# A change to a kernel

A Trainium2 kernel in raw Bass. Each change is traced through the code before it is run; then its result is given, and at the end why.

## The inputs

From the reference program:

~~~python
kernel_name = 'mk_gnn_preln_d1_gnn_r32_bf7e59'
~~~

The reference program's inputs, by name, type and shape:

~~~text
x: float32 [3125, 128]
src: int32 [103125]
dst: int32 [103125]
L0_gnn_Wq: float32 [2, 128, 128]
L0_gnn_bq: float32 [2, 128]
L0_gnn_Wk: float32 [2, 128, 128]
L0_gnn_bk: float32 [2, 128]
L0_gnn_Wv: float32 [2, 128, 128]
L0_gnn_bv: float32 [2, 128]
L0_gnn_Wo: float32 [2, 128, 128]
L0_gnn_bo: float32 [2, 128]
L0_gnn_Wpos: float32 [2, 128, 128]
L0_gnn_bpos: float32 [2, 128]
L0_gnn_Wdeg: float32 [2, 1, 128]
L0_gnn_bdeg: float32 [2, 128]
L0_gnn_ln1_g: float32 [2, 128]
L0_gnn_ln1_b: float32 [2, 128]
L0_gnn_ln2_g: float32 [2, 128]
L0_gnn_ln2_b: float32 [2, 128]
L0_gnn_W1: float32 [2, 128, 512]
L0_gnn_b1: float32 [2, 512]
L0_gnn_W2: float32 [2, 512, 128]
L0_gnn_b2: float32 [2, 128]
~~~

## The kernel

This version passes the check below. Parts that the changes do not touch are left out, as marked.

~~~python
from contextlib import ExitStack
import numpy as np
import concourse.bass as bass
from concourse import mybir
F32 = mybir.dt.float32
BF16 = mybir.dt.bfloat16
I32 = mybir.dt.int32
U32 = mybir.dt.uint32
U8 = mybir.dt.uint8
ALU = mybir.AluOpType
ACT = mybir.ActivationFunctionType
AX = mybir.AxisListType.X
ENG = mybir.EngineType
P = 128
N, D, H, L, FF = 3125, 128, 8, 2, 512
HD = D // H
E = 103125
BLOCKS = -(-N // P)
NP = BLOCKS * P
TAIL = N - (BLOCKS - 1) * P
TILES = -(-E // P)
G = 4
RING = 8
OH = 8
OHT = 4
SEAMS = BLOCKS - 1
SEAM_GROUPS = SEAMS // G
MAIN_GROUPS = -(-(TILES - SEAMS) // G)
GROUPS = SEAM_GROUPS + MAIN_GROUPS
MAIN = MAIN_GROUPS * G
TILES_P = SEAMS + MAIN
HOTS = 2 * SEAM_GROUPS + MAIN_GROUPS
ROW_END, ROW_BEGIN, ROW_MAIN = 0, 32, 32 + SEAMS
SC = -(-(ROW_MAIN + MAIN) // P)
TC = -(-TILES_P // P)
BODY = 4
BODIES = HOTS // BODY
REL_BUFS = 3
FC = FF // P
COUNT_CONSTS = 2
HIST_CONSTS = 3
STEP_CONSTS = 12
CONSTS = 26
KV = 2 * D
AGG = D + H
LO = 64
HI = NP // LO
PAIR = 2
RANKED = BLOCKS - 1
CHUNK_SIZES = (3, 3, 3, 3, 3, 3, 3, 2, 2)
CHUNKS = [(sum(CHUNK_SIZES[:c]), size) for c, size in enumerate(CHUNK_SIZES)]
NCH = len(CHUNKS)
CB = max(CHUNK_SIZES)
def ready(c):
    last = CHUNKS[c][0] + CHUNKS[c][1]
    return GROUPS if last == BLOCKS else SEAM_GROUPS - (-(last * (MAIN - 2) // RANKED) // G)
READY = [ready(c) for c in range(NCH)]
BASE = [r + 1 for r in READY]
HT = 52
HSTEPS = -(-TILES // HT)
HP = HT // PAIR
HE = HSTEPS * HT
W_POS, W_QKV, W_O, W_1, W_2 = 0, D, 4 * D, 5 * D, 5 * D + FF
W_COLS = W_2 + FC * D
V_G1, V_B1, V_G2, V_B2, V_POS, V_DEG, V_FF = range(W_COLS, W_COLS + 7)
V_WDEG = V_FF + FC
V_ROWS = V_WDEG + 1
R_QKV, R_O, R_2, RC = 0, 3, 4, 5
W_ALL = V_ROWS + RC
PARTS = 3
X_LOADS, X_BLOCKS = 5, 5
NAT = [(b, min(4, BLOCKS - b)) for b in range(0, BLOCKS, 4)]
NATS = len(NAT)
KV_PAIRS = [(b, min(2, BLOCKS - b)) for b in range(0, BLOCKS, 2)]
KV_EARLY = 4
KV_ORDER = [k for i in range(KV_EARLY) for k in (i, KV_EARLY + i)] + list(range(2 * KV_EARLY, len(KV_PAIRS)))
HALVES = [(0, 12), (12, BLOCKS)]
ROW_GROUPS = [19 + 17 * i for i in range(11)]
ROWS_A_SLOT = 8
ROW_SLOTS = -(-P // ROWS_A_SLOT)
ROW_TILE = G - 1
DVE_NORM, DVE_O, DVE_LN2, DVE_Y, DVE_LN1, DVE_QKV, DVE_SCORES, DVE_LOOP = 0, 2, 4, 9, 11, 13, 15, 17
PE_OUT, PE_O, PE_LN2, PE_FF, PE_Y, PE_LN1, PE_QKV = 1, 2, 5, 6, 8, 12, 13
ACT_OUT, ACT_STD2, ACT_LN2, ACT_FF, ACT_STD1, ACT_LN1, ACT_Q, ACT_LOOP = 1, 3, 5, 6, 10, 12, 15, 16
SP_OUT, SP_TABLE = 10, 15
SP_LOOP1, DVE_LOOP1_SCORES, ACT_LOOP1, DVE_LOOP1 = -6, 0, 0, 2
def loop1_slot(c):
    return 24 + 7 * c
SLOTS = BASE[-1] + DVE_LOOP + 1
LATE = NCH - 2
LATE_DVE = {DVE_LN2: -5, DVE_Y: 1, DVE_LN1: 5, DVE_QKV: 12, DVE_SCORES: 13, DVE_LOOP: 15}
LATE_PE = {PE_LN2: -4, PE_FF: -3, PE_FF + 1: -2, PE_Y: -1, PE_LN1: 5, PE_QKV: 9}
LATE_ACT = {ACT_STD2: -6, ACT_LN2: -4, ACT_FF: -3, ACT_FF + 1: -2, ACT_STD1: 2, ACT_LN1: 5, ACT_Q: 13, ACT_LOOP: 14}
LATE_SP = {SP_OUT: 6, SP_TABLE: 13}
DVE_NEXT, ACT_NEXT = 6, (12, 16)
def parts_at(s, late):
    for c in range(NCH) if s < GROUPS else reversed(range(NCH)):
        at = s - BASE[c]
        if c == LATE:
            moved = [part for part, slot in late.items() if BASE[-1] + slot == s]
            at = moved[0] if moved else -1 if at in late else at
        yield c, at
def step_of(n):
    return n // GROUPS, n % GROUPS
def gathers(n):
    return min(G, TILES - n % GROUPS * G)
def by_rows(n):
    return n % GROUPS in ROW_GROUPS
def pool_gathers(n):
    return gathers(n) - by_rows(n)
def row_turn(n):
    l, g = step_of(n)
    return l * len(ROW_GROUPS) + ROW_GROUPS.index(g)
def is_seam(n):
    return n % GROUPS < SEAM_GROUPS
def row_of(n, at_begin=False):
    g = n % GROUPS
    if g < SEAM_GROUPS:
        return (ROW_BEGIN if at_begin else ROW_END) + g * G
    return ROW_MAIN + (g - SEAM_GROUPS) * G
def hots(n):
    l, g = step_of(n)
    return range(l * HOTS + 2 * g, l * HOTS + 2 * g + 2) if g < SEAM_GROUPS else range(l * HOTS + SEAM_GROUPS + g, l * HOTS + SEAM_GROUPS + g + 1)
def group_of(m):
    l, h = divmod(m, HOTS)
    return l * GROUPS + (h // 2 if h < 2 * SEAM_GROUPS else h - SEAM_GROUPS)
def sums(n):
    return G + 1 if is_seam(n) else gathers(n)
def sums_by(n):
    return sum(sums(k) for k in range(n))
def landed(n):
    return 16 * sum(pool_gathers(k) for k in range(n % RING, n + 1, RING))
def blocks_by(c):
    return CHUNKS[c][0] + CHUNKS[c][1]
def turn_numbers():
    turns, used = {}, [0] * 8
    def use(phase, c, what, k):
        turns[phase, c, what] = (k, used[k])
        used[k] += 1
    use(0, 0, "posT", 1)
    use(0, 0, "bias", 4)
    use(0, 0, "u", 3)
    use(0, 0, "fold", 7)
    use(0, 0, "rankT", 1)
    for k in (2, 3, 0, 1):
        use(0, k, "rows", (5, 7)[k % 2])
    for c in range(NATS):
        use(0, c, "T", (6, 7)[c % 2])
    use(0, 0, "biasT", 5)
    use(0, 0, "wide", 5)
    for i in range(len(KV_PAIRS)):
        use(0, i, "kv", (3, 1, 4, 6, 7, 5)[i % 6])
    for c in range(NATS):
        use(0, c, "q", (1, 4, 5, 6, 7, 3)[c % 6])
    for l in range(1, L):
        use(0, l, "u", 4)
        use(0, l, "fold", 5)
    for phase in range(1, L + 1):
        for s in range(SLOTS):
            for c in range(NCH):
                a, b = (4, 6) if c == NCH - 1 else (3, 1) if c == NCH - 2 else (1, 3)
                at = s - BASE[c]
                if at == PE_OUT:
                    use(phase, c, "out", a)
                elif at == PE_O:
                    use(phase, c, "o", b)
                elif at == PE_LN2:
                    use(phase, c, "ln2", a)
                elif at in (PE_FF, PE_FF + 1):
                    use(phase, c, f"f{2 * (at - PE_FF)}", 5 if c == NCH - 1 and at > PE_FF else b)
                    use(phase, c, f"f{2 * (at - PE_FF) + 1}", 7 if c == NCH - 1 and at > PE_FF else a)
                elif at == PE_Y:
                    use(phase, c, "y", b)
                if phase < L:
                    if at == PE_LN1:
                        use(phase, c, "ln1", a)
                    elif at == PE_QKV and c == NCH - 1:
                        use(phase, c, "p0", 5)
                        use(phase, c, "p1", 7)
                        use(phase, c, "pq", b)
                    elif at == PE_QKV:
                        use(phase, c, "p0", a)
                        use(phase, c, "p1", b)
                    elif at == PE_QKV + 1 and CHUNKS[c][1] == 3:
                        use(phase, c, "p2", a)
    return turns
TURN = turn_numbers()
def build(nc, x_in, src_flat, src_tiles, dst_tiles, dst_last, weights, out):
    with ExitStack() as ctx:
        def sb(name, shape, dt=F32):
            return ctx.enter_context(nc.sbuf_tensor(name, shape, dt))
        def sem(name):
            return ctx.enter_context(nc.semaphore(name))
        bank = [ctx.enter_context(nc.psum_tensor(f"bank{i}", [P, 512], F32)) for i in range(8)]
        kv_table = [nc.dram_tensor(f"kv_table{l}", [NP, KV], F32, kind="Internal").ap() for l in range(L)]
        rel_table = nc.dram_tensor("rel_table", [SC * P, P], BF16, kind="Internal").ap()
        iota_free = sb("iota_free", [P, P])
        ones = sb("ones", [P, P])
        ones3 = sb("ones3", [PARTS, P], BF16)
        ident = sb("ident", [P, P])
        eps = sb("eps", [P, 1])
        minus_p = sb("minus_p", [P, 1])
        plus_p = sb("plus_p", [P, 1])
        zeros = sb("zeros", [P, G * H])
        valid = sb("valid", [P, BLOCKS])
        w = [sb(f"w{l}", [P, W_ALL]) for l in range(L)]
        bias_col = sb("bias_col", [P, L, RC])
        bias_bf = sb("bias_bf", [P, PARTS, L, RC], BF16)
        bias_f = sb("bias_f", [P, PARTS * L * RC])
        bias_parts = sb("bias_parts", [PARTS * L * RC, D], BF16)
        bias3 = sb("bias3", [PARTS, L * RC, D], BF16)
        u_deg = sb("u_deg", [P, L, 3 * D])
        kv_bias = sb("kv_bias", [P, KV])
        pos_bias = sb("pos_bias", [P, L])
        x = sb("x", [P, BLOCKS, D])
        xn = sb("xn", [P, 2, CB, D])
        xnT = sb("xnT", [P, 2, CB * P])
        qkv = sb("qkv", [P, 2, CB, 3 * D])
        hT = sb("hT", [P, FC, CB * P])
        q = sb("q", [P, BLOCKS, D])
        agg = sb("agg", [P, BLOCKS, AGG])
        loops = sb("loops", [P, BLOCKS, AGG])
        loop_kv = sb("loop_kv", [P, 2, CB, KV])
        x_nat = sb("x_nat", [P, BLOCKS, D])
        stats = sb("stats", [P, BLOCKS, 6])
        mv = sb("mv", [P, BLOCKS, 2])
        std = sb("std", [P, BLOCKS])
        rstd = sb("rstd", [P, BLOCKS])
        shift = sb("shift", [P, BLOCKS])
        x_sums = sb("x_sums", [P, 2, BLOCKS])
        loop_att = sb("loop_att", [P, BLOCKS * H])
        loop_nan = sb("loop_nan", [P, BLOCKS * H], U8)
        rsum = sb("rsum", [P, BLOCKS, H])
        rel = sb("rel", [P, SC * P])
        srcidx = sb("srcidx", [P, SC * P], U32)
        rankrow = sb("rankrow", [1, SC * P], I32)
        relT = sb("relT", [P, REL_BUFS, BODY, G * P], BF16)
        apart = sb("apart", [P, G * P], BF16)
        kvr = sb("kvr", [P, RING, G, KV])
        kv_rows = sb("kv_rows", [P, 2, KV])
        row_src = sb("row_src", [1, len(ROW_GROUPS), P], I32)
        onehot = sb("onehot", [P, OH, G, P])
        onehotT = sb("onehotT", [P, OHT, G, P])
        prod = sb("prod", [P, G, D])
        att = sb("att", [P, 2, G * H])
        attc = sb("attc", [P, 2, G * H])
        attnan = sb("attnan", [P, 2, G * H], U8)
        msg = sb("msg", [P, 2, G, AGG])
        last_i = sb("last_i", [P, TC], I32)
        last_f = sb("last_f", [P, TC])
        thr = sb("thr", [P, BLOCKS - 1])
        count = sb("count", [P, BLOCKS - 1])
        first = sb("first", [P, BLOCKS + 1])
        number = sb("number", [P, BLOCKS])
        pinned = sb("pinned", [P, BLOCKS])
        size = sb("size", [P, BLOCKS])
        key = sb("key", [P, BLOCKS])
        keydiag = sb("keydiag", [BLOCKS, BLOCKS])
        keycol = sb("keycol", [BLOCKS, 1])
        sizecol = sb("sizecol", [BLOCKS, 1])
        larger = sb("larger", [BLOCKS, 2, BLOCKS])
        after = sb("after", [BLOCKS, 1])
        backward = sb("backward", [BLOCKS, BLOCKS])
        placed = sb("placed", [BLOCKS, BLOCKS])
        begin = sb("begin", [P, BLOCKS])
        end = sb("end", [P, BLOCKS])
        ahead = sb("ahead", [P, BLOCKS])
        seam_of = sb("seam_of", [P, 2, BLOCKS])
        seam_tile = sb("seam_tile", [P, 2, BLOCKS])
        main_no = sb("main_no", [P, SC])
        permrow = sb("permrow", [1, BLOCKS], I32)
        stepno = sb("stepno", [P, SC])
        steprank = sb("steprank", [P, SC])
        stepblock = sb("stepblock", [P, SC])
        block128 = sb("block128", [P, SC])
        tile_f = sb("tile_f", [P, SC])
        tileno = sb("tileno", [P, SC], U32)
        rankT = sb("rankT", [SC, P], I32)
        blockrank = sb("blockrank", [1, BLOCKS], I32)
        deg = sb("deg", [P, 2, BLOCKS])
        degsq = sb("degsq", [P, BLOCKS])
        degsum = sb("degsum", [P, 1])
        degstd = sb("degstd", [P, 1])
        spare = onehot[:].rearrange("p o g c -> p (o g c)")
        below = spare[:, 0:(BLOCKS - 1) * TC].rearrange("p (b c) -> p b c", c=TC)
        ended, inside = (spare[:, P + k * SC * BLOCKS:P + (k + 1) * SC * BLOCKS].rearrange("p (c b) -> p c b", b=BLOCKS) for k in (1, 2))
        blockno = spare[0:BLOCKS, 6 * P:7 * P]
        src_nat = qkv[:].rearrange("p u b c -> p (u b c)")[:, 0:HE].bitcast(I32)
        spare = agg[:].rearrange("p b c -> p (b c)")
        low_i = spare[:, 0:HE].bitcast(I32)
        high_i = spare[:, HE:2 * HE].bitcast(I32)
        xn_nat = spare[:, 0:NP].rearrange("p (b c) -> p b c", c=D)
        spare = loops[:].rearrange("p b c -> p (b c)")
        xnT_nat = spare[:, 0:NP]
        x_raw = spare[:, 0:NP].rearrange("p (b c) -> p b c", c=D)
        x0 = x_nat
        spare = q[:].rearrange("p b c -> p (b c)")
        low, high = (spare[:, k * HE // 2:(k + 1) * HE // 2].bitcast(BF16) for k in range(2))
        spare = spare[:, HE:HE + 2 * SC * P]
        step_dst, step_src = (spare[:, k * SC * P:(k + 1) * SC * P].bitcast(I32) for k in range(2))
        spare = onehotT[:].rearrange("p u j e -> p (u j e)")
        step_dst_f, step_src_f = (spare[:, k * SC * P:(k + 1) * SC * P] for k in range(2))
        spare = kvr[:].rearrange("p r g c -> p (r g c)")
        kv_rest = spare[:, LO + (HI + LO) * HT:]
        spare = spare.bitcast(BF16)
        digit = spare[:, 0:2 * LO].rearrange("p (n e) -> p n e", e=2)
        spare = spare[:, 2 * LO:]
        oh_high = spare[:, 0:2 * HI * HT].rearrange("p (u q n e) -> p u q n e", u=2, q=HP, e=2)
        oh_low = spare[:, 2 * HI * HT:2 * (HI + LO) * HT].rearrange("p (u q n e) -> p u q n e", u=2, q=HP, e=2)
        rel_bf = prod[:].rearrange("p j d -> p (j d)")[:, 0:SC * P // 2].bitcast(BF16)
        spare = hT[:].rearrange("p f c -> p (f c)")
        wposT = spare[:, 0:L * D].rearrange("p (l c) -> p l c", l=L)
        wdeg_wide = spare[:, L * D:2 * L * D].rearrange("p (l c) -> p l c", l=L)
        counts = spare[:, 4 * D:4 * D + HI]
        halves = spare[:, 5 * D:5 * D + 3 * LO]
        degT = xn[0:BLOCKS, 0, 0, :]
        kv_nat = [(0, 16, onehot[:].rearrange("p o g c -> p (o g c)")), (16, 24, kv_rest), (24, BLOCKS, xn[:, 1, :, :].rearrange("p b c -> p (b c)"))]
        q_nat = qkv[:].rearrange("p u b c -> p u (b c)")[:, :, 0:G * D].rearrange("p u (b c) -> p u b c", c=D)
        s_x = [sem(f"s_x_in{k}") for k in range(X_LOADS)]
        s_last = sem("s_last")
        s_src = sem("s_src")
        s_w = [sem(f"s_w{l}") for l in range(L)]
# ... lines 323 to 413 left out
        s_clip = sem("s_clip")
        s_attc = sem("s_attc")
        s_ex = sem("s_ex")
        s_den = sem("s_den")
# ... lines 418 to 420 left out
        def blocks_of(t, c):
            b0, nb = CHUNKS[c]
            return t[:, b0:b0 + nb, :]
        def bank_blocks(phase, c, what):
            return bank[TURN[phase, c, what][0]][:, 0:CHUNKS[c][1] * D].rearrange("p (b c) -> p b c", c=D)
        def bank_cols(phase, c, what):
            return bank[TURN[phase, c, what][0]][:, 0:CHUNKS[c][1] * P]
        def full(phase, c, what):
            k, before = TURN[phase, c, what]
            return s_full[k], before + 1
        def read(phase, c, what):
            k, before = TURN[phase, c, what]
            return s_read[k], before + 1
        def buffer(phase, c):
            return (phase * NCH + c) % 2
        def stored(phase, c):
            return 16 * sum(CHUNKS[k][1] for p in range(1, phase + 1) for k in range(NCH)
                            if buffer(p, k) == buffer(phase, c) and (p, k) <= (phase, c))
        def kv_of(b0, nb):
            at = [(first_b, t) for first_b, end_b, t in kv_nat if first_b <= b0 and b0 + nb <= end_b]
            first_b, t = at[0]
            return t[:, (b0 - first_b) * KV:(b0 - first_b + nb) * KV].rearrange("p (b c) -> p b c", c=KV)
        def moved(c):
            return 16 * sum(NAT[k][1] for k in range(c % 2, c + 1, 2))
        def turn_no(phase, c):
            return (phase - 1) * NCH + c + 1
        def last_p(c):
            return "pq" if c == NCH - 1 else f"p{CHUNKS[c][1] - 1}"
        def sum_ps(n, j):
            each = -(-sums(n) // 2)
            return bank[4 + 2 * (n % 2) + j // each][:, j % each * AGG:(j % each + 1) * AGG]
# ... lines 452 to 459 left out
        def by_block(t, n, size_of=BLOCKS):
            return t.unsqueeze(1).broadcast_to([P, n, size_of])
        def read_block_ranks(engine, b0, nb):
            return nc.values_load_multi_w_load_instructions(blockrank[0:1, b0:b0 + nb], engines=(engine,), min_val=0, max_val=BLOCKS - 1,
                                                            skip_runtime_bounds_check_because="how many blocks have fewer steps")[1]
        def read_ranks(engine, n):
            if is_seam(n):
                return read_block_ranks(engine, n % GROUPS * G, sums(n))
            return nc.values_load_multi_w_load_instructions(rankrow[0:1, row_of(n):row_of(n) + G], engines=(engine,), min_val=0, max_val=BLOCKS - 1,
                                                            skip_runtime_bounds_check_because="a count of the blocks whose steps have ended")[1]
        def read_perm(engine, b0, nb, top=BLOCKS - 1):
            return nc.values_load_multi_w_load_instructions(permrow[0:1, b0:b0 + nb], engines=(engine,), min_val=0, max_val=top,
                                                            skip_runtime_bounds_check_because="the number of the block that has a rank")[1]
# ... lines 473 to 539 left out
            def load_x0():
                sp.wait_ge(s_x_ranked, 16 * BLOCKS)
                for b0, nb in NAT:
                    for j, r in enumerate(read_block_ranks(ENG.SP, b0, nb)):
                        sp.dma_start(x0[:, bass.ds(r, 1), :], by_block[:, b0 + j:b0 + j + 1, :]).then_inc(s_x0, 16)
            def store_table(l, c):
                b0, nb = CHUNKS[c]
                blocks = read_perm(ENG.SP, b0, nb)
                table = kv_table[l].rearrange("(b p) c -> p b c", p=P)
                for j, b in enumerate(blocks):
                    sp.wait_ge(*read(l, c, f"p{j}"))
                    sp.dma_start(table[:, bass.ds(b, 1), :], qkv[:, buffer(l, c), j:j + 1, D:3 * D]).then_inc(s_table[buffer(l, c)], 16)
            def store_out(c):
                b0, nb = CHUNKS[c]
                ranks = read_perm(ENG.SP, b0, min(nb, RANKED - b0), RANKED - 1)
                sp.wait_ge(*read(L, c, "y"))
                by_block = out[0:RANKED * P, :].rearrange("(b p) c -> p b c", p=P)
                for j, b in enumerate(ranks):
                    sp.dma_start(by_block[:, bass.ds(b, 1), :], x[:, b0 + j:b0 + j + 1, :]).then_inc(s_out, 16)
                if blocks_by(c) == BLOCKS:
                    sp.dma_start(out[RANKED * P:N, :], x[0:TAIL, RANKED, :]).then_inc(s_out, 16)
            def fetch_rows(l, i, part):
                k = l * len(ROW_GROUPS) + i
                if part == 0:
                    if i == 0:
                        if l == 0:
                            sp.wait_ge(s_first_table, 16 * len(KV_PAIRS))
                        else:
                            for u in range(2):
                                c = NCH - 1 - u
                                sp.wait_ge(s_table[buffer(l, c)], stored(l, c))
                    if k >= 2:
                        sp.wait_ge(s_msg, (k - 2) // len(ROW_GROUPS) * GROUPS + ROW_GROUPS[(k - 2) % len(ROW_GROUPS)] + 1)
                p0, p1 = part * ROWS_A_SLOT, min(P, (part + 1) * ROWS_A_SLOT)
                nodes = nc.values_load_multi_w_load_instructions(row_src[0:1, i, p0:p1], engines=(ENG.SP,), min_val=0, max_val=NP - 1,
                                                                 skip_runtime_bounds_check_because="the number of a node")[1]
                for p, node in zip(range(p0, p1), nodes):
                    sp.dma_start(kv_rows[p:p + 1, k % 2, :], kv_table[l][bass.ds(node, 1), :]).then_inc(s_kv_rows[k % 2], 16)
            for l in range(L):
                for s in range(SLOTS):
                    for body in range(REL_BUFS, L * BODIES):
                        if s < GROUPS and group_of((body - REL_BUFS + 1) * BODY - 1) - 1 == l * GROUPS + s:
                            rel_rows(body)
                    for i, g in enumerate(ROW_GROUPS):
                        part = s - (g - 3 - ROW_SLOTS)
                        if 0 <= part < ROW_SLOTS:
                            fetch_rows(l, i, part)
                    if (l, s) == (0, 2 * BODY):
                        load_x0()
                    for c, at in parts_at(s, LATE_SP):
                        if l == 0 and s - loop1_slot(c) == SP_LOOP1:
                            load_loops(c)
                        if l + 1 < L and at == SP_TABLE:
                            store_table(l + 1, c)
                        if l + 1 == L and at == SP_OUT:
                            store_out(c)
            sp.wait_ge(s_out, 16 * BLOCKS)
        @program.gpsimd
        def _(pool):
            def iota(t, pattern, base, per_partition=0):
                pool.iota(t, pattern, base=base, channel_multiplier=per_partition, allow_small_or_imprecise_dtypes=True).then_inc(s_const, 1)
            iota(thr[:], [[P, BLOCKS - 1]], P)
            pool.memset(ones[:], 1.0).then_inc(s_const, 1)
            iota(digit, [[1, LO], [0, 2]], 0)
            iota(pinned[:, 0:RANKED], [[1, RANKED]], 0)
            pool.memset(pinned[:, RANKED:BLOCKS], 1e6).then_inc(s_const, 1)
            pool.memset(first[:, 0:1], -1.0).then_inc(s_const, 1)
            pool.memset(first[:, BLOCKS:BLOCKS + 1], float(TILES_P)).then_inc(s_const, 1)
            pool.memset(ident[:], 0.0).then_inc(s_const, 1)
            iota(plus_p[:], [[0, 1]], 0, 1)
            iota(backward[:], [[-1, BLOCKS]], BLOCKS - 1)
            iota(blockno, [[0, P]], 0, 1)
            pool.wait_ge(s_const, STEP_CONSTS - 1)
            pool.affine_select(out=ident[:], in_=ident[:], compare_op=ALU.not_equal, fill=1.0, base=0, pattern=[[-1, P]], channel_multiplier=1).then_inc(s_const, 1)
            iota(stepno[:], [[P, SC]], 0, 1)
            iota(main_no[:], [[P, SC]], 0, 1)
            iota(number[:], [[1, BLOCKS]], 0)
            iota(iota_free[:], [[1, P]], 0)
            iota(minus_p[:], [[0, 1]], 0, -1)
            for t, value in ((valid[:], 1.0), (ones3[:], 1.0), (eps[:], 1e-5), (zeros[:], 0.0), (halves, 0.0)):
                pool.memset(t, value).then_inc(s_const, 1)
            pool.wait_ge(s_const, CONSTS - 4)
            pool.affine_select(out=main_no[:, 0:1], in_=main_no[:, 0:1], compare_op=ALU.is_ge, fill=0.0, base=-ROW_MAIN, pattern=[[0, 1]], channel_multiplier=1).then_inc(s_const, 1)
            pool.affine_select(out=valid[:], in_=valid[:], compare_op=ALU.is_ge, fill=0.0, base=N - 1, pattern=[[-P, BLOCKS]], channel_multiplier=-1).then_inc(s_const, 1)
            for k, rows_of in enumerate((slice(0, LO), slice(LO, 2 * LO))):
                pool.wait_ge(s_const, CONSTS - 2 + k)
                pool.tensor_copy(halves[rows_of, LO:2 * LO], ident[rows_of, rows_of]).then_inc(s_const, 1)
            pool.wait_ge(s_const, CONSTS)
            def fetch_rows(rows_of, tiles):
                for c in range(SC):
                    pool.indirect_dma_start(rows_of[:, c * P:(c + 1) * P], None, tiles, bass.IndirectOffsetOnAxis(ap=tileno[:, c:c + 1], axis=0)).then_inc(s_rows, 16)
            def split_bias():
                pool.wait_ge(*read(0, 0, "bias"))
                for k in range(PARTS):
                    pool.tensor_copy(bias_bf[:, k, :, :], bias_col[:]).then_inc(s_split, 1)
                    pool.wait_ge(s_split, 2 * k + 1)
                    if k < PARTS - 1:
                        pool.tensor_tensor(bias_col[:], bias_col[:], bias_bf[:, k, :, :], ALU.subtract).then_inc(s_split, 1)
                        pool.wait_ge(s_split, 2 * k + 2)
                pool.tensor_copy(bias_f[:], bias_bf[:].rearrange("p k l c -> p (k l c)")).then_inc(s_split, 1)
            for l in range(L):
                pool.wait_ge(s_w[l], 16)
                pool.tensor_copy(wdeg_wide[:, l, :], w[l][:, V_WDEG:V_WDEG + 1].broadcast_to([P, D])).then_inc(s_wdeg, 1)
            pool.wait_ge(s_tileno, 1)
            fetch_rows(step_dst, dst_tiles)
            fetch_rows(step_src, src_tiles)
            split_bias()
            pool.wait_ge(s_rows, 16 * 2 * SC)
            pool.tensor_copy(step_dst_f, step_dst).then_inc(s_rows_f, 1)
            pool.tensor_copy(step_src_f, step_src).then_inc(s_rows_f, 1)
            pool.wait_ge(s_rows_f, 1)
            pool.wait_ge(s_block128, 1)
            by_step = step_dst_f.rearrange("p (c e) -> p c e", e=P)
            pool.tensor_tensor(by_step, by_step, block128[:].unsqueeze(2).broadcast_to([P, SC, P]), ALU.subtract).then_inc(s_rows_f, 1)
            pool.wait_ge(s_rows_f, 3)
            pool.tensor_copy(rel_bf, step_dst_f).then_inc(s_rel_bf, 1)
            for c in range(NATS):
                pool.wait_ge(*full(0, c, "T"))
            pool.memset(agg[:], 0.0).then_inc(s_zero, 1)
            for k in (2, 3):
                pool.wait_ge(*read(0, k, "rows"))
            for n in range(L * GROUPS):
                l, g = step_of(n)
                if n == 0:
                    pool.wait_ge(s_first_table, 16 * len(KV_PAIRS))
                elif g == 0:
                    for u in range(2):
                        c = NCH - 1 - u
                        pool.wait_ge(s_table[buffer(l, c)], stored(l, c))
                if n >= RING:
                    pool.wait_ge(s_msg, n - RING + 1)
                for j in range(pool_gathers(n)):
                    step = row_of(n, at_begin=True) + j
                    pool.indirect_dma_start(kvr[:, n % RING, j, :], None, kv_table[l], bass.IndirectOffsetOnAxis(ap=srcidx[:, step:step + 1], axis=0)).then_inc(s_kv[n % RING], 16)
        @program.tensor
        def _(pe):
            def claim(phase, c, what):
                k, before = TURN[phase, c, what]
                if before:
                    pe.wait_ge(s_read[k], before)
            def use(phase, c, what):
                return bank[TURN[phase, c, what][0]]
            def bias_row(o, l, r, rows=1, begins=False):
                return pe.matmul(o, ones3[:], bias3[:, l * RC + r:l * RC + r + rows, :].rearrange("k c e -> k (c e)"), start=begins, stop=not begins)
            pe.wait_ge(s_const, COUNT_CONSTS)
            pe.wait_ge(s_count, 1)
            pe.matmul(bank[0][:, 0:BLOCKS - 1], ones[:], count[:], start=True, stop=True).then_inc(s_first_ps, 1)
            def hist_step(k):
                pe.wait_ge(s_hist_oh, k + 1)
                buf = k % 2
                for t in range(HP):
                    two, e = t // 2 * PAIR, t % 2
                    mm = pe.matmul(counts_ps, oh_low[:, buf, two:two + PAIR, :, e].rearrange("p i n -> p (i n)"), oh_high[:, buf, two:two + PAIR, :, e].rearrange("p i n -> p (i n)"),
                                   start=k == 0 and t == 0, stop=k == HSTEPS - 1 and t == HP - 1)
                mm.then_inc(s_hist_mm, 1)
            def fold_bias():
                pe.wait_ge(s_const, CONSTS)
                claim(0, 0, "posT")
                for l in range(L):
# ... lines 699 to 707 left out
            def fold_degree(l):
                claim(0, l, "u")
                pe.wait_ge(s_wdeg, l + 1)
                pe.matmul(use(0, l, "u")[:, 0:3 * D], wdeg_wide[:, l, :], w[l][:, W_QKV:W_QKV + 3 * D], start=True, stop=True).then_inc(full(0, l, "u")[0], 1)
            def fold_positions(l):
                claim(0, l, "fold")
                pe.wait_ge(*read(0, 0, "posT"))
                pe.matmul(use(0, l, "fold")[:, 0:3 * D], wposT[:, l, :], w[l][:, W_QKV:W_QKV + 3 * D], start=True, stop=True).then_inc(full(0, l, "fold")[0], 1)
            def turn_bias():
                pe.wait_ge(s_split, 2 * PARTS)
                claim(0, 0, "biasT")
                pe.transpose(use(0, 0, "biasT")[0:PARTS * L * RC, 0:D], bias_f[:], ident[:]).then_inc(full(0, 0, "biasT")[0], 1)
            def turn_ranks():
                pe.wait_ge(s_steprank, 1)
                claim(0, 0, "rankT")
                pe.transpose(use(0, 0, "rankT")[0:SC, 0:P], steprank[:], ident[:]).then_inc(full(0, 0, "rankT")[0], 1)
# ... lines 724 to 731 left out
            def turn_nat(c):
                b0, nb = NAT[c]
                pe.wait_ge(s_xn_nat, b0 + nb)
                claim(0, c, "T")
                for j in range(nb):
                    mm = pe.transpose(use(0, c, "T")[:, j * P:(j + 1) * P], xn_nat[:, b0 + j, :], ident[:])
                mm.then_inc(full(0, c, "T")[0], 1)
# ... lines 739 to 750 left out
            def spread_bias():
                pe.wait_ge(s_bias3, 16 * PARTS)
                claim(0, 0, "wide")
                pe.matmul(use(0, 0, "wide")[:, 0:KV], ones3[:], bias3[:, R_QKV + 1:R_QKV + 3, :].rearrange("k c e -> k (c e)"), start=True, stop=True).then_inc(full(0, 0, "wide")[0], 1)
            def queries(c):
                b0, nb = NAT[c]
# ... lines 757 to 798 left out
            for h in range(2):
                mm = pe.matmul(deg_ps, halves[:, (1 - h) * LO:(3 - h) * LO], counts[:, h::2], start=h == 0, stop=h == 1)
            mm.then_inc(s_deg_ps, 1)
            keys_values(3)
# ... lines 803 to 828 left out
            def project(phase, c, j):
                claim(phase, c, f"p{j}")
                o = use(phase, c, f"p{j}")[:, 0:3 * D]
                bias_row(o, phase, R_QKV, 3, begins=True)
                pe.wait_ge(*read(phase, c, "ln1"))
                pe.matmul(o, xnT[:, buffer(phase, c), j * P:(j + 1) * P], w[phase][:, W_QKV:W_QKV + 3 * D], start=False, stop=True).then_inc(full(phase, c, f"p{j}")[0], 1)
# ... lines 835 to 856 left out
            def hidden(phase, c, f):
                l = phase - 1
                pe.wait_ge(*read(phase, c, "ln2"))
                claim(phase, c, f"f{f}")
                pe.matmul(bank_cols(phase, c, f"f{f}"), w[l][:, W_1 + f * P:W_1 + (f + 1) * P], xnT[:, buffer(phase, c), 0:CHUNKS[c][1] * P], start=True, stop=True).then_inc(full(phase, c, f"f{f}")[0], 1)
# ... lines 862 to 939 left out
        def _(act):
            def root_var(s_var, var, source, target, s_done):
                act.wait_ge(s_var, var)
                act.activation(target, source, ACT.Sqrt, bias=eps[:]).then_inc(s_done, 1)
            act.wait_ge(s_digits_i, 1)
            act.copy(low, low_i).then_inc(s_digits, 1)
            act.wait_ge(s_digits_i, 2)
            act.copy(high, high_i).then_inc(s_digits, 1)
            act.wait_ge(s_const, CONSTS)
            for b in range(BLOCKS):
                if b % X_BLOCKS == 0:
# ... lines 951 to 957 left out
            def rectify(b0, b1):
                for b in range(b0, b1):
                    act.activation(x_nat[:, b, :], x_raw[:, b, :], ACT.Relu, bias=shift[:, b:b + 1], scale=rstd[:, b:b + 1], accum_out=x_sums[:, 0, b:b + 1]).then_inc(s_relu, 1)
            def square(b0, b1):
                act.wait_ge(s_relu, b1)
                act.wait_ge(s_squares_in, BLOCKS)
                for b in range(b0, b1):
                    act.activation(xn_nat[:, b, :], x_nat[:, b, :], ACT.Square, accum_out=x_sums[:, 1, b:b + 1]).then_inc(s_squares, 1)
            def first_layer_root(h):
                b0, b1 = HALVES[h]
                root_var(s_var0, h + 1, mv[:, b0:b1, 1], std[:, b0:b1], s_std)
            def first_layer_norm(h):
                b0, b1 = HALVES[h]
                act.wait_ge(s_shift, h + 2)
                act.wait_ge(s_squares, b1)
                for b in range(b0, b1):
                    act.activation(xn_nat[:, b, :], x_nat[:, b, :], ACT.Identity, bias=shift[:, b:b + 1], scale=rstd[:, b:b + 1]).then_inc(s_xn_nat, 1)
            def untranspose_nat(c):
                cols = slice(NAT[c][0] * P, (NAT[c][0] + NAT[c][1]) * P)
                act.wait_ge(*full(0, c, "T"))
                act.activation(xnT_nat[:, cols], bank[TURN[0, c, "T"][0]][:, 0:cols.stop - cols.start], ACT.Identity,
                               bias=w[0][:, V_B1:V_B1 + 1], scale=w[0][:, V_G1:V_G1 + 1]).then_inc(read(0, c, "T")[0], 1)
            def keep_rows(k):
                act.wait_ge(*full(0, k, "rows"))
                cols = slice(k % 2 * 4 * P, min(SC, (k % 2 + 1) * 4) * P)
                act.copy((rel, srcidx)[k // 2][:, cols], bank[TURN[0, k, "rows"][0]][:, 0:cols.stop - cols.start]).then_inc(read(0, k, "rows")[0], 1)
            def keep_degree(l):
                act.wait_ge(*full(0, l, "u"))
                act.copy(u_deg[:, l, :], bank[TURN[0, l, "u"][0]][:, 0:3 * D]).then_inc(read(0, l, "u")[0], 1)
# ... lines 987 to 1015 left out
            def loop1_exp(c):
                b0, nb = CHUNKS[c]
                act.wait_ge(s_loop1_att, c + 1)
                act.activation(loops[:, b0:b0 + nb, D:AGG], loop_att[:, b0 * H:(b0 + nb) * H].rearrange("p (b h) -> p b h", h=H), ACT.Exp).then_inc(s_loop1_ex, 1)
# ... lines 1020 to 1031 left out
            def keep_queries(phase, c):
                act.wait_ge(*read(phase, c, last_p(c)))
                act.copy(blocks_of(q, c), qkv[:, buffer(phase, c), 0:CHUNKS[c][1], 0:D]).then_inc(s_q, 1)
            def loop_exp(phase, c):
                b0, nb = CHUNKS[c]
                act.wait_ge(s_loop_att, turn_no(phase, c))
                act.activation(agg[:, b0:b0 + nb, D:AGG], loop_att[:, b0 * H:(b0 + nb) * H].rearrange("p (b h) -> p b h", h=H), ACT.Exp).then_inc(s_loop_ex, 1)
# ... lines 1039 to 1046 left out
            def dense_parts(phase, s):
                for c, at in parts_at(s, LATE_ACT):
# ... lines 1049 to 1053 left out
                    elif at == ACT_STD2:
                        root_var(s_var2, (phase - 1) * BLOCKS + by, mv[:, b0:by, 1], std[:, b0:by], s_std2)
                        if c == NCH - 1:
                            act.activation(degsq[:, 0:1], eps[:], ACT.Gelu)
                    elif at == ACT_LN2:
                        untranspose(phase, c, "ln2")
# ... lines 1060 to 1086 left out
            def edge_exp(n):
                act.wait_ge(s_attc, n + 1)
                t = gathers(n)
                act.activation(ex[:, 0:t * H], attc[:, n % 2, 0:t * H], ACT.Exp).then_inc(s_ex, 1)
                if n >= 2:
                    act.wait_ge(s_agg_ps, n - 1)
                act.activation(msg[:, n % 2, 0:t, D:AGG], attc[:, n % 2, 0:t * H].rearrange("p (j h) -> p j h", h=H), ACT.Exp).then_inc(s_den, 1)
            edge_spread(0)
            edge_spread(1)
# ... lines 1096 to 1108 left out
        def _(dve):
            links = [0]
            def link(instruction):
                links[0] += 1
                instruction.then_inc(s_chain, 1)
                dve.wait_ge(s_chain, links[0])
            def hist_digit(k, oh, values, count_of):
                shape = [P, HP, count_of, 2]
                of_step = values[:, k * HT:(k + 1) * HT].rearrange("p (q e) -> p q e", e=2)
                return dve.tensor_tensor(oh[:, k % 2, :, :, :], digit[:, 0:count_of, :].unsqueeze(1).broadcast_to(shape), of_step.unsqueeze(2).broadcast_to(shape), ALU.is_equal)
            def hist_low(k):
                if k >= 2:
                    dve.wait_ge(s_hist_mm, k - 1)
                hist_digit(k, oh_low, low, LO)
            def hist_high(k):
                hist_digit(k, oh_high, high, HI).then_inc(s_hist_oh, 1)
            def scale_and_shift(n, b0, b1):
                dve.wait_ge(s_std, n + 1)
                dve.reciprocal(rstd[:, b0:b1], std[:, b0:b1]).then_inc(s_rstd, 1)
                dve.wait_ge(s_rstd, n + 1)
                dve.scalar_tensor_tensor(out=shift[:, b0:b1], in0=mv[:, b0:b1, 0], scalar=-1.0, in1=rstd[:, b0:b1], op0=ALU.mult, op1=ALU.mult).then_inc(s_shift, 1)
# ... lines 1130 to 1137 left out
            def first_layer_var(h):
                b0, b1 = HALVES[h]
                dve.wait_ge(s_squares, b1)
                link(dve.tensor_scalar(mv[:, b0:b1, 0], x_sums[:, 0, b0:b1], 1.0 / D, None, ALU.mult))
                link(dve.tensor_tensor(shift[:, b0:b1], mv[:, b0:b1, 0], mv[:, b0:b1, 0], ALU.mult))
                dve.scalar_tensor_tensor(out=mv[:, b0:b1, 1], in0=x_sums[:, 1, b0:b1], scalar=1.0 / D, in1=shift[:, b0:b1], op0=ALU.mult, op1=ALU.subtract).then_inc(s_var0, 1)
                dve.wait_ge(s_var0, h + 1)
# ... lines 1145 to 1157 left out
            def place_steps():
# ... lines 1159 to 1161 left out
                dve.tensor_copy(blockrank[:], bank[0][0:1, BLOCKS:2 * BLOCKS]).then_inc(s_blockrank, 1)
                link(dve.tensor_scalar(begin[:], bank[0][:, 2 * BLOCKS:3 * BLOCKS], float(ROW_MAIN), None, ALU.add))
                link(dve.tensor_tensor(end[:], begin[:], size[:], ALU.add))
                link(dve.scalar_tensor_tensor(out=ahead[:], in0=first[:, 0:BLOCKS], scalar=1.0, in1=begin[:], op0=ALU.add, op1=ALU.subtract))
                dve.wait_ge(s_const, CONSTS)
                dve.tensor_scalar(seam_of[:, 0, :], number[:], plus_p[:], float(-ROW_END), ALU.subtract, ALU.is_equal)
                link(dve.tensor_scalar(seam_of[:, 1, :], number[:], plus_p[:], float(1 - ROW_BEGIN), ALU.subtract, ALU.is_equal))
                dve.tensor_tensor(seam_tile[:, 0, :], seam_of[:, 0, :], first[:, 1:BLOCKS + 1], ALU.mult)
                link(dve.tensor_tensor(seam_tile[:, 1, :], seam_of[:, 1, :], first[:, 0:BLOCKS], ALU.mult))
# ... lines 1171 to 1182 left out
                link(dve.tensor_tensor(tile_f[:], tile_f[:], main_no[:], ALU.add))
                dve.tensor_scalar(tileno[:], tile_f[:], float(TILES_P - 1), None, ALU.min).then_inc(s_tileno, 1)
                link(dve.tensor_tensor(inside, inside, by_block(number[:], SC), ALU.mult))
                dve.tensor_reduce(stepblock[:], inside, AX, ALU.add).then_inc(s_stepblock, 1)
                dve.wait_ge(s_stepblock, 1)
                dve.tensor_scalar(block128[:], stepblock[:], float(P), None, ALU.mult).then_inc(s_block128, 1)
            def scale_queries():
                for l in range(L):
# ... lines 1191 to 1195 left out
            def position_bias():
                dve.wait_ge(*full(0, 0, "bias"))
                added = bank[TURN[0, 0, "bias"][0]][:, 0:L * 3].rearrange("p (l c) -> p l c", l=L)
                dve.tensor_tensor(bias_col[:, :, R_QKV:R_QKV + 3], bias_col[:, :, R_QKV:R_QKV + 3], added, ALU.add).then_inc(read(0, 0, "bias")[0], 1)
            def fold_positions(l):
                dve.wait_ge(*full(0, l, "fold"))
                dve.tensor_tensor(w[l][:, W_QKV:W_QKV + 3 * D], w[l][:, W_QKV:W_QKV + 3 * D], bank[TURN[0, l, "fold"][0]][:, 0:3 * D], ALU.add).then_inc(read(0, l, "fold")[0], 1)
# ... lines 1203 to 1238 left out
            def keep_early(i):
                b0, nb = KV_PAIRS[i]
                k = TURN[0, i, "kv"][0]
                dve.wait_ge(*full(0, i, "kv"))
                dve.tensor_tensor(kv_of(b0, nb), bank[k][:, 0:nb * KV].rearrange("p (b c) -> p b c", c=KV), kv_bias[:].unsqueeze(1).broadcast_to([P, nb, KV]), ALU.add).then_inc(s_read[k], 1)
# ... lines 1244 to 1261 left out
            dve.wait_ge(s_deg_ps, 1)
            dve.scalar_tensor_tensor(out=deg[:, 0, :], in0=deg_ps, scalar=1.0 - (E + N) / N, in1=valid[:], op0=ALU.add, op1=ALU.mult).then_inc(s_deg_in, 1)
            keep_early(2)
            dve.wait_ge(s_degstd, 1)
# ... lines 1266 to 1274 left out
            def by_head(t):
                return t.rearrange("p b (h d) -> p b h d", d=HD)
# ... lines 1277 to 1307 left out
            def add_to_x(phase, c, which):
                dve.wait_ge(*full(phase, c, which))
                dve.tensor_tensor(blocks_of(x, c), blocks_of(x, c), bank_blocks(phase, c, which), ALU.add).then_inc(read(phase, c, which)[0], 1)
                dve.wait_ge(*read(phase, c, which))
            def add_x0(c):
                dve.tensor_tensor(blocks_of(x, c), blocks_of(x, c), blocks_of(x0, c), ALU.add).then_inc(s_x0_added, 1)
                dve.wait_ge(s_x0_added, c + 1)
# ... lines 1315 to 1339 left out
            def self_scores(queries, keys, b0, nb, s_done):
                cols = slice(b0 * H, (b0 + nb) * H)
                link(dve.tensor_tensor(prod[:, 0:nb, :], queries, keys, ALU.mult))
                link(dve.tensor_reduce(loop_att[:, cols], prod[:, 0:nb, :].rearrange("p b (h d) -> p (b h) d", d=HD), AX, ALU.add))
                link(dve.tensor_tensor(loop_nan[:, cols], loop_att[:, cols], loop_att[:, cols], ALU.not_equal))
                link(dve.tensor_scalar(loop_att[:, cols], loop_att[:, cols], -50.0, 50.0, ALU.max, ALU.min))
                dve.copy_predicated(loop_att[:, cols], loop_nan[:, cols], zeros[:, 0:nb * H]).then_inc(s_done, 1)
            def loop_scores(phase, c):
                b0, nb = CHUNKS[c]
                u = buffer(phase, c)
                dve.wait_ge(*read(phase, c, last_p(c)))
                if c == NCH - 1:
                    for j in range(nb):
                        dve.wait_ge(*read(phase, c, f"p{j}"))
                self_scores(qkv[:, u, 0:nb, 0:D], qkv[:, u, 0:nb, D:2 * D], b0, nb, s_loop_att)
            def loop_values(phase, c):
                b0, nb = CHUNKS[c]
                dve.wait_ge(s_loop_ex, turn_no(phase, c))
                dve.tensor_tensor(by_head(agg[:, b0:b0 + nb, 0:D]), by_head(qkv[:, buffer(phase, c), 0:nb, 2 * D:3 * D]),
                                  agg[:, b0:b0 + nb, D:AGG].unsqueeze(3).broadcast_to([P, nb, H, HD]), ALU.mult).then_inc(s_agg0, 1)
            def loop1_scores(c):
                b0, nb = CHUNKS[c]
                dve.wait_ge(s_loop1_kv[c % 2], 16 * sum(CHUNKS[k][1] for k in range(c % 2, c + 1, 2)))
                self_scores(blocks_of(q, c), loop_kv[:, c % 2, 0:nb, 0:D], b0, nb, s_loop1_att)
            def loop1_values(c):
                b0, nb = CHUNKS[c]
                dve.wait_ge(s_loop1_ex, c + 1)
                dve.tensor_tensor(by_head(loops[:, b0:b0 + nb, 0:D]), by_head(loop_kv[:, c % 2, 0:nb, D:KV]),
                                  loops[:, b0:b0 + nb, D:AGG].unsqueeze(3).broadcast_to([P, nb, H, HD]), ALU.mult).then_inc(s_loop1, 1)
            def dense_parts(phase, s):
                for c, at in parts_at(s, LATE_DVE):
                    nb = CHUNKS[c][1]
                    if phase == 1:
                        if s - loop1_slot(c) == DVE_LOOP1_SCORES:
                            loop1_scores(c)
                        elif s - loop1_slot(c) == DVE_LOOP1:
                            loop1_values(c)
                    if at == DVE_NORM:
                        attention_norm(phase, c)
                    elif at == DVE_O:
                        add_to_x(phase, c, "o")
                        norm_stats(c, s_var2)
                    elif at == DVE_LN2:
                        normalise(phase, c, s_std2, s_rstd2, s_xn2)
                        if phase == L:
                            add_x0(c)
                    elif at == DVE_Y:
                        add_to_x(phase, c, "y")
                        if phase < L:
                            norm_stats(c, s_var1)
                    if phase < L:
                        if at == DVE_LN1:
                            normalise(phase, c, s_std1, s_rstd1, s_xn1)
                        elif at == DVE_QKV and c == NCH - 1:
                            qkv_out_last(phase, c)
                        elif at == DVE_QKV:
                            qkv_out(phase, c, 0)
                            qkv_out(phase, c, 1)
                        elif at == DVE_QKV + 1 and nb == 3:
                            qkv_out(phase, c, 2)
                        elif at == DVE_SCORES:
                            loop_scores(phase, c)
                        elif at == DVE_LOOP:
                            loop_values(phase, c)
            def edge_onehot(n):
                for h, m in enumerate(hots(n)):
                    row = row_of(n, at_begin=h == 1)
                    if m >= OH:
                        dve.wait_ge(s_agg_ps, group_of(m - OH) + 1)
                    dve.tensor_tensor(onehot[:, m % OH, :, :], iota_ps.unsqueeze(1).broadcast_to([P, G, P]),
                                      rel[:, row:row + G].unsqueeze(2).broadcast_to([P, G, P]), ALU.is_equal).then_inc(s_oh, 1)
            def edge_prod(n):
                dve.wait_ge(s_kv[n % RING], landed(n))
                dve.wait_ge(s_qe, n + 1)
                t = pool_gathers(n)
                if by_rows(n):
                    k = row_turn(n)
                    dve.wait_ge(s_kv_rows[k % 2], 16 * P * (k // 2 + 1))
                    dve.tensor_tensor(prod[:, t, :], kv_rows[:, k % 2, 0:D], bank[2][:, t * D:(t + 1) * D], ALU.mult)
                dve.tensor_tensor(prod[:, 0:t, :], kvr[:, n % RING, 0:t, 0:D], bank[2][:, 0:t * D].rearrange("p (j c) -> p j c", c=D), ALU.mult).then_inc(s_prod, 1)
            def edge_att(n):
                dve.wait_ge(s_prod, n + 1)
                t = gathers(n)
                dve.tensor_reduce(att[:, n % 2, 0:t * H], prod[:, 0:t, :].rearrange("p j (h d) -> p (j h) d", d=HD), AX, ALU.add).then_inc(s_att, 1)
            def edge_clip(n):
                dve.wait_ge(s_att, n + 1)
                cols = slice(0, gathers(n) * H)
                dve.tensor_tensor(attnan[:, n % 2, cols], att[:, n % 2, cols], att[:, n % 2, cols], ALU.not_equal)
                dve.tensor_scalar(attc[:, n % 2, cols], att[:, n % 2, cols], -50.0, 50.0, ALU.max, ALU.min).then_inc(s_clip, 1)
            def edge_guard(n):
                dve.wait_ge(s_clip, n + 1)
                cols = slice(0, gathers(n) * H)
                dve.copy_predicated(attc[:, n % 2, cols], attnan[:, n % 2, cols], zeros[:, cols]).then_inc(s_attc, 1)
            def edge_msg(n):
                dve.wait_ge(s_ex, n + 1)
                t = pool_gathers(n)
                if by_rows(n):
                    dve.tensor_tensor(by_head(msg[:, n % 2, t:t + 1, 0:D]), by_head(kv_rows[:, row_turn(n) % 2:row_turn(n) % 2 + 1, D:KV]),
                                      ex[:, t * H:(t + 1) * H].rearrange("p (j h) -> p j h", h=H).unsqueeze(3).broadcast_to([P, 1, H, HD]), ALU.mult)
                dve.tensor_tensor(by_head(msg[:, n % 2, 0:t, 0:D]), by_head(kvr[:, n % RING, 0:t, D:KV]),
                                  ex[:, 0:t * H].rearrange("p (j h) -> p j h", h=H).unsqueeze(3).broadcast_to([P, t, H, HD]), ALU.mult).then_inc(s_msg, 1)
            def edge_add(n, j, ranks):
                if j == 0:
                    dve.wait_ge(s_agg_ps, n + 1)
                dve.wait_ge(s_agg, sums_by(n) + j)
                target = agg[:, bass.ds(ranks[j], 1), :].rearrange("p a c -> p (a c)")
                dve.tensor_tensor(target, target, sum_ps(n, j), ALU.add).then_inc(s_agg, 1)
            def edge_iteration(n):
                g = n % GROUPS
                ranks = read_ranks(ENG.DVE, n - 2) if g >= 2 else None
                def add(j):
                    if g >= 2:
                        edge_add(n - 2, j, ranks)
                edge_prod(n)
                add(0)
                if g >= 1:
                    edge_msg(n - 1)
                add(1)
                edge_att(n)
                add(2)
                edge_clip(n)
                add(3)
                if g >= 2 and is_seam(n - 2):
                    add(G)
                if g + 2 < GROUPS:
                    edge_onehot(n + 2)
                edge_guard(n)
            dve.tensor_copy(iota_ps, iota_free[:]).then_inc(s_iota_ps, 1)
            def queries_nat(c):
                b0, nb = NAT[c]
                k = TURN[0, c, "q"][0]
                dve.wait_ge(*full(0, c, "q"))
                if c >= 2:
                    dve.wait_ge(s_q_ranked[c % 2], moved(c - 2))
                for j in range(nb):
                    ins = dve.scalar_tensor_tensor(out=q_nat[:, c % 2, j, :], in0=u_deg[:, 0, 0:D], scalar=deg[:, 0, b0 + j:b0 + j + 1], in1=bank[k][:, j * D:(j + 1) * D], op0=ALU.mult, op1=ALU.add)
                ins.then_inc(s_read[k], 1)
                dve.wait_ge(*read(0, c, "q"))
            for c in range(NATS):
                queries_nat(c)
                if c == 1:
                    dve.wait_ge(s_degT_ps, 1)
                    dve.tensor_copy(degT, degT_ps).then_inc(s_degT, 1)
                elif c == 3:
                    dve.wait_ge(s_degR_ps, 1)
                    dve.tensor_copy(deg[:, 1, :], degR_ps).then_inc(s_degR, 1)
                    dve.wait_ge(s_first_table, 16 * len(KV_PAIRS))
                    dve.wait_ge(s_iota_ps, 1)
                    for k in range(2):
                        dve.wait_ge(*read(0, k, "rows"))
                    edge_onehot(0)
                    edge_onehot(1)
            for l in range(1, L):
                fold_positions(l)
            dve.wait_ge(s_rel_table, 16)
            for u in range(2):
                dve.wait_ge(s_q_ranked[u], moved(NATS - 1 - (NATS - 1 - u) % 2))
            dve.wait_ge(s_zero, 1)
            for l in range(L):
                if l:
                    dve.wait_ge(s_agg0, l * NCH)
                for s in range(SLOTS):
                    n = l * GROUPS + s
                    if s < GROUPS:
                        edge_iteration(n)
                    elif s == GROUPS:
                        edge_msg(n - 1)
                        for k in (n - 2, n - 1):
# ... lines 1508 to 1518 left out
OUT_SHAPE = (N, D)
def kernel(**inputs):
    import concourse.bacc as bacc
    from concourse.bass_utils import run_bass_kernel_spmd
    def get(name):
        return np.asarray(inputs["L0_gnn_" + name])
    x_pad = np.concatenate([np.asarray(inputs["x"]), np.zeros((NP - N, D), np.float32)])
    pad = TILES_P * P - E
    src_tiles = np.concatenate([np.asarray(inputs["src"]), np.full(pad, NP - 1, np.int32)]).reshape(TILES_P, P)
# ... lines 1528 to 1542 left out
    args = {k: nc.dram_tensor(k, a.shape, mybir.dt.from_np(a.dtype), kind="ExternalInput").ap() for k, a in arrays.items()}
    out = nc.dram_tensor("out", OUT_SHAPE, F32, kind="ExternalOutput").ap()
# ... lines 1545 to 1548 left out
~~~

## The check

Each version is built for the chip and then run in the instruction-level simulator with its race detector on. The run must end, and the outputs must be finite and agree with the reference within bounds. A version can fail by a data race, a semaphore race, a deadlock, NaN or inf, wrong values, a read of memory that it has not written, or a refusal by the build. The simulator fills memory that was never written with NaN and refuses most reads of bytes that still belong to an earlier tile.

## Change 1, to the kernel above

~~~diff
--- before.py
+++ after.py
@@ -40,7 +40,7 @@
 COUNT_CONSTS = 2
 HIST_CONSTS = 3
 STEP_CONSTS = 12
-CONSTS = 26
+CONSTS = 27
 KV = 2 * D
 AGG = D + H
 LO = 64
@@ -202,6 +202,7 @@
         minus_p = sb("minus_p", [P, 1])
         plus_p = sb("plus_p", [P, 1])
         zeros = sb("zeros", [P, G * H])
+        lowest = sb("lowest", [P, 1])
         valid = sb("valid", [P, BLOCKS])
         w = [sb(f"w{l}", [P, W_ALL]) for l in range(L)]
         bias_col = sb("bias_col", [P, L, RC])
@@ -244,7 +245,6 @@
         prod = sb("prod", [P, G, D])
         att = sb("att", [P, 2, G * H])
         attc = sb("attc", [P, 2, G * H])
-        attnan = sb("attnan", [P, 2, G * H], U8)
         msg = sb("msg", [P, 2, G, AGG])
         last_i = sb("last_i", [P, TC], I32)
         last_f = sb("last_f", [P, TC])
@@ -616,7 +616,7 @@
             iota(number[:], [[1, BLOCKS]], 0)
             iota(iota_free[:], [[1, P]], 0)
             iota(minus_p[:], [[0, 1]], 0, -1)
-            for t, value in ((valid[:], 1.0), (ones3[:], 1.0), (eps[:], 1e-5), (zeros[:], 0.0), (halves, 0.0)):
+            for t, value in ((valid[:], 1.0), (ones3[:], 1.0), (eps[:], 1e-5), (zeros[:], 0.0), (lowest[:], float("-inf")), (halves, 0.0)):
                 pool.memset(t, value).then_inc(s_const, 1)
             pool.wait_ge(s_const, CONSTS - 4)
             pool.affine_select(out=main_no[:, 0:1], in_=main_no[:, 0:1], compare_op=ALU.is_ge, fill=0.0, base=-ROW_MAIN, pattern=[[0, 1]], channel_multiplier=1).then_inc(s_const, 1)
@@ -1424,12 +1424,11 @@
             def edge_clip(n):
                 dve.wait_ge(s_att, n + 1)
                 cols = slice(0, gathers(n) * H)
-                dve.tensor_tensor(attnan[:, n % 2, cols], att[:, n % 2, cols], att[:, n % 2, cols], ALU.not_equal)
                 dve.tensor_scalar(attc[:, n % 2, cols], att[:, n % 2, cols], -50.0, 50.0, ALU.max, ALU.min).then_inc(s_clip, 1)
             def edge_guard(n):
                 dve.wait_ge(s_clip, n + 1)
                 cols = slice(0, gathers(n) * H)
-                dve.copy_predicated(attc[:, n % 2, cols], attnan[:, n % 2, cols], zeros[:, cols]).then_inc(s_attc, 1)
+                dve.scalar_tensor_tensor(out=attc[:, n % 2, cols], in0=att[:, n % 2, cols], scalar=lowest[:], in1=attc[:, n % 2, cols], op0=ALU.is_ge, op1=ALU.mult).then_inc(s_attc, 1)
             def edge_msg(n):
                 dve.wait_ge(s_ex, n + 1)
                 t = pool_gathers(n)
~~~

### Trace

1. The hunks, in order.
- `CONSTS` goes from 26 to 27; touches every `s_const` wait written with `CONSTS`.
- New SBUF tensor `lowest`, `[P, 1]` fp32.
- `attnan` is removed.
- One more Pool memset, `lowest[:]` to `-inf`, before `halves`; one more `s_const` increment.
- `edge_clip` loses the `not_equal` instruction.
- `edge_guard` becomes a `scalar_tensor_tensor` reading `att`, `lowest`, `attc` and writing `attc`; still increments `s_attc`.

2. Does the `s_const` count reach 27? Increments in order: `thr` 1, `ones` 2, `digit` 3, `pinned` iota 4, `pinned` memset 5, `first` 6 and 7, `ident` 8, `plus_p` 9, `backward` 10, `blockno` 11. Then `wait_ge(s_const, STEP_CONSTS - 1)` asks for 11, and `affine_select` gives 12, equal to `STEP_CONSTS`. Iotas `stepno`, `main_no`, `number`, `iota_free`, `minus_p` give 13 to 17. Six memsets give 18 to 23: `valid`, `ones3`, `eps`, `zeros`, `lowest` (22), `halves` (23). `wait_ge(s_const, CONSTS - 4)` asks for 23, everything issued so far. The two `affine_select` give 24 and 25. In the `halves` loop k = 0 waits for 25 and gives 26; k = 1 waits for 26 and gives 27. `pool.wait_ge(s_const, CONSTS)` asks for 27, the total. With five memsets the same count gives 22 and 26, the old constants, so the count agrees.

3. Can a wait be met by different increments? Waits at 23, 25, 26 each equal the number of increments issued before the Pool itself blocks there. 27 is the final value, used by `pe` in `fold_bias`, by `act`, and by `dve` in `place_steps`. `COUNT_CONSTS`, `HIST_CONSTS` and `STEP_CONSTS` (2, 3, 12) fall before the inserted memset and name the same instructions as before. Their DVE uses lie partly in lines left out.

4. Is `lowest` written before DVE reads it? The writer is increment 22. The printed `dve.wait_ge(s_const, CONSTS)` in `place_steps` needs 27. The call of `place_steps` is left out, but it must run ahead of the edge loop: it increments `s_tileno`, Pool waits `pool.wait_ge(s_tileno, 1)` before any gather, and `edge_prod(0)` waits `s_kv[0]` for those gathers. `edge_guard(0)` comes after `edge_prod(0)`. Nothing printed writes `lowest` again.

5. The new read of `att[:, n % 2, cols]` in `edge_guard`. The writer is `edge_att(n)`, incrementing `s_att` to n + 1; `edge_clip(n)` waits for that, and `edge_guard(n)` waits `s_clip >= n + 1`, which also covers the write of `attc`. `cols` is `0:gathers(n) * H` in all three: TILES = 806, GROUPS = 6 + 196 = 202; n = 0 and n = 100 give 32 columns; g = 201 gives min(4, 806 − 804) = 2, 16 columns. Only written columns are read.

6. Can `edge_att(n + 2)` overwrite `att` slot n % 2 before `edge_guard(n)` has read it? The last read of `att` moved from `edge_clip` to `edge_guard`, so this needs its own chain. For n = 0: `edge_guard(0)` increments `s_attc` to 1; `edge_exp(0)` waits `s_attc >= 1` and increments `s_ex` to 1; in iteration 1, `edge_msg(0)` has `dve.wait_ge(s_ex, 1)`. `edge_att(2)` is issued in iteration 2, behind that wait. n = 100 closes alike with value 101. At the layer edge, n = 200 closes through `edge_msg(200)` in iteration 201, and n = 201 through `edge_msg(n - 1)` at `s == GROUPS`, waiting `s_ex >= 202`, ahead of `edge_att(203)`.

7. What went with the removed instruction? It carried no wait and no increment; `s_clip` still comes from the `tensor_scalar`. Apart from its declaration, `attnan` was named only in the two edited lines of the printed code. `zeros` stays in use in `self_scores`. The write of `attc` and its readers in `edge_exp` keep the same semaphores.

8. Values. For finite `att`, `att is_ge -inf` is 1.0, and 1.0 times `attc` is `attc`, the clipped score as before. `-inf` enters only a comparison, so no product holds it. For a NaN score the mask is 0 and the result depends on what max/min make of NaN; the Trainium skill does not say. A NaN score needs NaN or inf in `kvr`, `kv_rows` or bank 2, or an overflow in the products; padded edges gather row NP − 1 = 3199, from zero-padded `x`, normalised with `eps`, which is finite.

9. Legality. All operands are fp32 SBUF starting at partition 0, so the start-partition comparison of `scalar_tensor_tensor` inputs, pointer scalar included, described in the Trainium skill ("VectorE: DVE Perf Modes") is met. A `[P, 1]` scalar is a pointer scalar; the output coincides exactly with `in1`. Space shrinks: 64 bytes out, 4 in. Whether the builder encodes a `-inf` memset, or the simulator objects to an inf held in SBUF and read as an operand, the Trainium skill does not say.

10. Weighing. Counts, ordering and values close on printed lines. The riskiest new accesses are the late read of `att`, closed by `dve.wait_ge(s_ex, n + 1)` in `edge_msg`, and the read of `lowest`, closed by `dve.wait_ge(s_const, CONSTS)`. The open risk is the `-inf` constant itself being flagged as non-finite on the way, then a refusal of the immediate; neither follows from printed code. The version is expected to pass.

Verdict before the run: it passes the check (chance of passing: 62 in 100).

### Result

The version produced NaN or inf.

~~~text
NonfiniteError: lowest has 128 nonfinite elements, 100%
~~~

## Trying a fix

Steps 9 and 10 raised this risk: the message's `lowest`, 128 elements, is the `[P, 1]` tensor that Pool fills with `float("-inf")`. The repair tried here supplies a finite floor that no finite score lies below, and the memset alone sets it.

~~~diff
--- before.py
+++ after.py
@@ -617,5 +617,5 @@
             iota(iota_free[:], [[1, P]], 0)
             iota(minus_p[:], [[0, 1]], 0, -1)
-            for t, value in ((valid[:], 1.0), (ones3[:], 1.0), (eps[:], 1e-5), (zeros[:], 0.0), (lowest[:], float("-inf")), (halves, 0.0)):
+            for t, value in ((valid[:], 1.0), (ones3[:], 1.0), (eps[:], 1e-5), (zeros[:], 0.0), (lowest[:], float(np.finfo(np.float32).min)), (halves, 0.0)):
                 pool.memset(t, value).then_inc(s_const, 1)
             pool.wait_ge(s_const, CONSTS - 4)
~~~

The most negative finite fp32 number gives a mask of 1.0 for every finite score, so `attc` keeps its clipped value. The count of 27, the sizes and the waits are untouched. A score of minus infinity would now give 0 instead of -50, which finite inputs should not produce. The remaining risk is a fault in `edge_guard` hidden until now, since the message arose at the constant; its ordering closes on printed waits. Chance of passing: 88 in 100.

The patched version passed the check.

The run confirms that the patched version passes with a finite floor in `lowest`; it was not run on a chip. The patch only quiets the check: `lowest` holds no infinity any more, while for finite scores the program computes the same mask and the same result as with `-inf`. The calls of `place_steps` and `edge_exp` stand in left-out lines, so the ordering that the try calls closed on printed waits rests on those lines too. It gives up a score of minus infinity, which now becomes 0 where the clip alone gives -50. No other printed memset needs mending.

## Why change 1 failed

The deciding fact comes from the message: the simulator refused `lowest`, all of whose 128 elements are non-finite, although the printed code uses them only in a comparison. Before the change the guard compared `att` with itself through `ALU.not_equal` and took its replacement from `zeros`, so no constant had to be infinite.

By the code only the checker objects: `-inf` feeds `ALU.is_ge` alone, whose mask multiplies the clipped `attc`. Nothing printed shows a NaN score going through `max`, `min` and `mult`, so the run does not show that the new guard still turns such a score into 0, as the old one did.

The trace in hindsight. Step 9 reached the place and left open whether "the simulator objects to an inf held in SBUF and read as an operand". Step 10 named the constant "the open risk" and then set it aside with "neither follows from printed code". The assumption was that only values reaching a product or an output count, as in step 8: "`-inf` enters only a comparison, so no product holds it." That sentence is true, but it does not settle the check, which lists NaN or inf as a failure of its own. The printed memset writes the infinities on every schedule, and every other printed memset value is finite, from -1.0 to `1e6`. That certainty should have ranked first. The patched version changes that one value and passes, with the counts and waits of steps 2 to 6 left as they were.

To carry over. When a change adds a constant tensor, check whether its fill value is inf or NaN: this simulator refused an SBUF tensor set to `-inf` though it served only as a comparison scalar, and passed the same tensor filled with the most negative finite fp32 number.
